# A change to a kernel

A Trainium2 kernel in Tile for eight cores. Each change is traced through the code before it is run; then its result is given, and at the end why.

## The inputs

From the reference program:

~~~python
kernel_name = 'mk_audio_tower_d1_tok_aud1d1024_r4_793f22'
~~~

The reference program's inputs, by name, type and shape, before any split over the cores:

~~~text
x: bfloat16 [16, 4000]
L0_tok_W_h: bfloat16 [512, 32]
L0_tok_b_h: bfloat16 [512]
L0_tok_W_o: bfloat16 [256, 512]
L0_tok_b_o: bfloat16 [256]
L0_tok_W_r: bfloat16 [256, 32]
L0_tok_b_r: bfloat16 [256]
L0_attn_W_dq: bfloat16 [256, 64]
L0_attn_W_uq: bfloat16 [64, 256]
L0_attn_W_dkv: bfloat16 [256, 64]
L0_attn_W_uk: bfloat16 [64, 256]
L0_attn_W_uv: bfloat16 [64, 256]
L0_attn_W_o: bfloat16 [256, 256]
L0_ffn_router_w: bfloat16 [256, 8]
L0_ffn_router_b: bfloat16 [8]
L0_ffn_w1: bfloat16 [8, 256, 1024]
L0_ffn_b1: bfloat16 [8, 1024]
L0_ffn_w2: bfloat16 [8, 1024, 256]
L0_ffn_b2: bfloat16 [8, 256]
~~~

## The kernel

This version passes the check below.

~~~python
import concourse.bass as bass
import concourse.tile as tile
from concourse import mybir
from concourse.replica_groups import get_cc_xor_peer_info
BF = mybir.dt.bfloat16
F32 = mybir.dt.float32
F16 = mybir.dt.float16
I32 = mybir.dt.int32
U32 = mybir.dt.uint32
U16 = mybir.dt.uint16
ACT = mybir.ActivationFunctionType
ALU = mybir.AluOpType
AX = mybir.AxisListType
ENG = mybir.EngineType
MESH = ("core_a", "core_b", "hbm")
NEG = -1.0e30
T = 125
def input_shard_spec():
    return {"x": (MESH, None)}
def kernel(tc, ins, outs):
    nc = tc.nc
    out = outs[0][:, :, :]
    W = {k.replace("L0_", ""): v[tuple(slice(None) for _ in v.shape)] for k, v in ins.items()}
    def after(later, earlier):
        tc.add_manual_dep(later.ins, earlier.ins.name,
                          mybir.DependencyInfo(mybir.DependencyClass.NoSync, mybir.DependencyReason.DATA),
                          reason="issue order")
        return later
    with tc.tile_pool(name="const", bufs=1) as cp, \
            tc.tile_pool(name="work", bufs=2) as wp, \
            tc.tile_pool(name="hid", bufs=4) as hp, \
            tc.tile_pool(name="big", bufs=2) as bp, \
            tc.tile_pool(name="ps", bufs=8, space=bass.MemoryType.PSUM) as pp:
        pid = nc.partition_id()
        xin = cp.tile([T, 4, 16], BF, name="xin")
        nc.sync.dma_start(out=xin[:], in_=W["x"].flatten().rearrange("(t p f) -> p t f", t=4, p=T))
        wh_n = cp.tile([128, 4, 32], BF, name="wh_n")
        nc.scalar.dma_start(out=wh_n[:], in_=W["tok_W_h"].rearrange("(i p) f -> p i f", p=128))
        whT = cp.tile([34, 512], BF, name="whT")
        nc.sync.dma_start(out=whT[32:33, :], in_=W["tok_b_h"].unsqueeze(0))
        wo_n = cp.tile([128, 2, 512], BF, name="wo_n")
        nc.scalar.dma_start(out=wo_n[:], in_=W["tok_W_o"].rearrange("(i p) f -> p i f", p=128))
        wr_n = cp.tile([128, 2, 32], BF, name="wr_n")
        nc.sync.dma_start(out=wr_n[:], in_=W["tok_W_r"].rearrange("(i p) f -> p i f", p=128))
        wrT = cp.tile([34, 256], BF, name="wrT")
        nc.sync.dma_start(out=wrT[32:33, :], in_=W["tok_b_o"].unsqueeze(0))
        nc.sync.dma_start(out=wrT[33:34, :], in_=W["tok_b_r"].unsqueeze(0))
        wd = cp.tile([128, 2, 128], BF, name="wd")
        nc.sync.dma_start(out=wd[:, :, 0:64], in_=W["attn_W_dq"].rearrange("(c p) f -> p c f", p=128))
        nc.sync.dma_start(out=wd[:, :, 64:128], in_=W["attn_W_dkv"].rearrange("(c p) f -> p c f", p=128))
        wu = cp.tile([128, 256], BF, name="wu")
        nc.sync.dma_start(out=wu[0:64, :], in_=W["attn_W_uq"])
        nc.sync.dma_start(out=wu[64:128, :], in_=W["attn_W_uk"])
        wv = cp.tile([128, 256], BF, name="wv")
        nc.sync.dma_start(out=wv[64:128, :], in_=W["attn_W_uv"])
        wo2 = cp.tile([128, 4, 256], BF, name="wo2")
        wo_src = W["attn_W_o"].rearrange("(g j d) f -> j d g f", g=4, j=4)
        wo2_fill = nc.vector.memset(wo2[:], 0.0)
        for j in range(4):
            nc.sync.dma_start(out=wo2[32 * j:32 * j + 16, :, :], in_=wo_src[j])
        rw = cp.tile([128, 2, 8], BF, name="rw")
        nc.sync.dma_start(out=rw[:], in_=W["ffn_router_w"].rearrange("(c p) f -> p c f", p=128))
        rb = cp.tile([128, 8], BF, name="rb")
        nc.sync.dma_start(out=rb[:], in_=W["ffn_router_b"].partition_broadcast(128))
        b1n = cp.tile([8, 1024], BF, name="b1n")
        nc.sync.dma_start(out=b1n[:], in_=W["ffn_b1"])
        b2r = cp.tile([128, 8, 256], BF, name="b2r")
        nc.sync.dma_start(out=b2r[:].rearrange("p e f -> p (e f)"), in_=W["ffn_b2"].flatten().partition_broadcast(128))
        w1 = cp.tile([128, 8, 2, 1024], BF, name="w1")
        w2 = cp.tile([128, 8, 8, 256], BF, name="w2")
        for e in range(8):
            nc.sync.dma_start(out=w1[:, e], in_=W["ffn_w1"][e].rearrange("(c p) f -> p c f", p=128))
            nc.sync.dma_start(out=w2[:, e], in_=W["ffn_w2"][e].rearrange("(c p) f -> p c f", p=128))
        filler = cp.tile([128, 500], BF, name="filler")
        nc.vector.memset(filler[:], 0.0)
        ident = cp.tile([128, 128], BF, name="ident")
        nc.gpsimd.memset(ident[:], 1.0)
        nc.gpsimd.affine_select(out=ident[:], in_=ident[:], pattern=[[-1, 128]], compare_op=ALU.is_equal,
                                fill=0.0, base=0, channel_multiplier=1)
        xcT = cp.tile([34, 500], BF, name="xcT")
        after(wo2_fill, nc.vector.memset(xcT[:], 1.0))
        maskS = cp.tile([T, T], BF, name="maskS")
        nc.vector.memset(maskS[:], 0.0)
        nc.gpsimd.affine_select(out=maskS[:], in_=maskS[:], pattern=[[-1, T]], compare_op=ALU.is_ge,
                                fill=NEG, base=0, channel_multiplier=1)
        maskT = cp.tile([T, T], BF, name="maskT")
        nc.vector.memset(maskT[:], 0.0)
        last_select = nc.gpsimd.affine_select(out=maskT[:], in_=maskT[:], pattern=[[1, T]], compare_op=ALU.is_ge,
                                              fill=NEG, base=0, channel_multiplier=-1)
        onecol = cp.tile([128, 4, 32], F32, name="onecol_src")
        nc.vector.memset(onecol[:], 0.0)
        nc.vector.memset(onecol[:, :, 16:17], 1.0)
        ones32 = cp.tile([T, 32], BF, name="ones32")
        nc.vector.memset(ones32[:], 1.0)
        epsc = cp.tile([128, 1], F32, name="epsc")
        nc.vector.memset(epsc[:], 1e-5)
        wuq = cp.tile([128, 4, 4, 32], BF, name="wuq")
        mpad = cp.tile([T, 4, 4, 128], BF, name="mpad")
        vpad = cp.tile([T, 4, 16, 32], BF, name="vpad")
        for t_ in (wuq, mpad, vpad):
            after(nc.gpsimd.memset(t_[:], 0.0), last_select)
        indic = cp.tile([128, 1], F32, name="indic")
        indb = cp.tile([128, 128], BF, name="indb")
        nc.vector.tensor_mul(indb[:], ident[:], onecol[:].rearrange("p a b -> p (a b)"))
        nc.vector.tensor_reduce(out=indic[:], in_=indb[:], axis=AX.X, op=ALU.add)
        def warm(n):
            fbank = bank([128, 512])
            for _ in range(n):
                nc.tensor.matmul(fbank[:, 0:500], lhsT=filler[:, 0:128], rhs=filler[:], start=True, stop=True)
        def bank(shape, dt=F32):
            return pp.tile(shape, dt, name="bank_b" if dt == BF else "bank_f", tag="bank")
        table_silu = nc.scalar.preload_act_table_set("silu_and_others")
        with tc.manual_schedule(engines={ENG.PE}):
            warm(7)
            pt = bank([128, 512], BF)
            for i in range(4):
                nc.tensor.transpose(pt[0:32, i * 128:(i + 1) * 128], wh_n[:, i, :], ident[:])
            nc.vector.tensor_copy(whT[0:32, :], pt[0:32, 0:512])
            pt = bank([128, 512], BF)
            for t in range(4):
                nc.tensor.transpose(pt[0:16, t * 128:t * 128 + T], xin[:, t, :], ident[0:T, 0:T])
            nc.vector.tensor_copy(xcT[0:16, :].rearrange("p (t q) -> p t q", t=4),
                                  pt[0:16, :].rearrange("p (t q) -> p t q", t=4)[:, :, 0:T])
            woT = cp.tile([128, 4, 256], BF, name="woT")
            for i in range(2):
                pt = bank([128, 512], BF)
                for c in range(4):
                    nc.tensor.transpose(pt[:, c * 128:(c + 1) * 128], wo_n[:, i, c * 128:(c + 1) * 128], ident[:])
                nc.vector.tensor_copy(woT[:, :, i * 128:(i + 1) * 128], pt[:].rearrange("p (c f) -> p c f", c=4))
            hidT = cp.tile([128, 4, 500], BF, name="hidT")
            for c in range(4):
                ph = bank([128, 512])
                nc.tensor.matmul(ph[:, 0:500], lhsT=whT[0:33, c * 128:(c + 1) * 128], rhs=xcT[0:33, :],
                                 start=True, stop=True)
                silu = after(nc.scalar.activation(hidT[:, c, :], ph[:, 0:500], ACT.Silu), table_silu)
                if c == 0:
                    pt = bank([128, 256], BF)
                    for i in range(2):
                        nc.tensor.transpose(pt[0:32, i * 128:(i + 1) * 128], wr_n[:, i, :], ident[:])
                    nc.vector.tensor_copy(wrT[0:32, :], pt[0:32, 0:256])
            nc.gpsimd.tensor_copy(wuq[:, :, :, 0:16], wu[:].rearrange("p (g j d) -> p g j d", g=4, j=4))
        table_exp = after(nc.scalar.preload_act_table_set("natural_log_exp_and_others"), silu)
        def act(dst, src, func=ACT.Identity, **kw):
            return after(nc.scalar.activation(dst, src, func, **kw), table_exp)
        hs = cp.tile([T, 4, 256], F32, name="hs")
        parts = [cp.tile([T, 2, 256], BF, name=f"part{n}") for n in range(2)]
        xn = cp.tile([T, 4, 256], BF, name="xn")
        x2n = cp.tile([T, 4, 256], BF, name="x2n")
        x2T = cp.tile([128, 500, 2], BF, name="x2T")
        xnT = [cp.tile([128, 2, 250], BF, name=f"xnT{b}") for b in range(2)]
        cT = [cp.tile([128, 250], BF, name=f"cT{b}") for b in range(2)]
        QT = [cp.tile([128, 4, 250], BF, name=f"QT{b}") for b in range(2)]
        KT = [cp.tile([128, 4, 250], BF, name=f"KT{b}") for b in range(2)]
        oTs = [cp.tile([128, 4, 250], BF, name=f"oT{b}") for b in range(2)]
        PTs = [(bp.tile([128, 4, 4, 250], BF, name="big")[0:T], cp.tile([T, 4, 4, T], BF, name=f"PT1_{b}")) for b in range(2)]
        mview = mpad[:].rearrange("p t g (j r) -> p t j g r", r=32)
        def normalise_rows(srcs, dst):
            return scale_rows(srcs, dst, *row_moments(srcs)[0:2])
        def row_moments(srcs):
            n = len(srcs)
            mv = wp.tile([T, 2, 2], F32, name="mv")
            for i, src in enumerate(srcs):
                st = wp.tile([T, 6], F32, name="st")
                nc.vector.bn_stats(st[:], src)
                aggr = nc.vector.bn_aggr(mv[:, i, :], st[:])
            rstd = wp.tile([T, 2], F32, name="rstd")
            act(rstd[:, 0:n], mv[:, 0:n, 1], ACT.Ln, bias=epsc[0:T, :])
            final = act(rstd[:, 0:n], rstd[:, 0:n], ACT.Exp, scale=-0.5)
            return mv, rstd, aggr, final
        def scale_rows(srcs, dst, mv, rstd):
            for i, src in enumerate(srcs):
                last = nc.vector.tensor_scalar(dst[:, i, :], src, mv[:, i, 0:1], rstd[:, i:i + 1], ALU.subtract, ALU.mult)
            return last
        def transpose_rows(src, dstT, n):
            pt = bank([128, 2, n, 128], BF)
            for i in range(n):
                for c in range(2):
                    nc.tensor.transpose(pt[:, c, i, 0:T], src[:, i, c * 128:(c + 1) * 128], ident[0:T, 0:T])
            act(dstT.rearrange("p c (i q) -> p c i q", i=n), pt[:, :, :, 0:T])
        phs = []
        def tokens():
            phs.extend(bank([T, 256]) for _ in range(4))
            def part(c, ts):
                for t in ts:
                    if c < 0:
                        nc.tensor.matmul(phs[t][:], lhsT=xcT[0:34, t * T:(t + 1) * T], rhs=wrT[0:34, :], start=True, stop=False)
                    else:
                        nc.tensor.matmul(phs[t][:], lhsT=hidT[:, c, t * T:(t + 1) * T], rhs=woT[:, c, :], start=False, stop=(c == 3))
            for c, ts in [(-1, range(4))] + [(c, (0, 1)) for c in range(3)] + [(0, (2,)), (3, (0, 1)), (0, (3,))] + [(c, (2, 3)) for c in range(1, 4)]:
                part(c, ts)
            for b in range(2):
                normal = normalise_rows([phs[2 * b + i][:] for i in range(2)], xn[:, 2 * b:2 * b + 2, :])
            return normal
        def keep_tokens(b, behind):
            for t in range(2 * b, 2 * b + 2):
                after(act(hs[:, t, :], phs[t][:]), behind)
            if b == 1:
                nc.gpsimd.tensor_copy(parts[0][:], hs[:, 2:4])
                nc.gpsimd.tensor_sub(parts[1][:], hs[:, 2:4], parts[0][:])
        def project(b):
            transpose_rows(xn[:, 2 * b:2 * b + 2, :], xnT[b][:], 2)
            yield
            pc = bank([128, 250])
            for c in range(2):
                nc.tensor.matmul(pc[:], lhsT=wd[:, c, :], rhs=xnT[b][:, c, :], start=(c == 0), stop=(c == 1))
            keep_tokens(b, act(cT[b][:], pc[:]))
            yield
            for a in range(2):
                pq, pk = bank([128, 512]), bank([128, 512])
                for p_, r in ((pq, slice(0, 64)), (pk, slice(64, 128))):
                    for g in (2 * a, 2 * a + 1):
                        nc.tensor.matmul(p_[:, (g % 2) * 250:(g % 2) * 250 + 250],
                                         lhsT=wuq[r, g].rearrange("p j d -> p (j d)"), rhs=cT[b][r, :],
                                         start=True, stop=True)
                qd, kd = (t_[b][:, 2 * a:2 * a + 2, :].rearrange("p g q -> p (g q)") for t_ in (QT, KT))
                if b == 0:
                    nc.vector.tensor_copy(qd, pq[:, 0:500])
                else:
                    act(qd, pq[:, 0:500])
                act(kd, pk[:, 0:500], bias=indic[:])
                yield
        def values(b):
            for t in range(2 * b, 2 * b + 2):
                pv = bank([T, 256])
                nc.tensor.matmul(pv[:], lhsT=cT[b][64:128, (t % 2) * T:(t % 2 + 1) * T], rhs=wv[64:128, :], start=True, stop=True)
                act(vpad[:, t, :, 0:16], pv[:].rearrange("p (h d) -> p h d", h=16))
        def scores(gs, jp, n, moff, mask, lhs, rhs, ps):
            ps += [bank([T, 512]) for _ in range(2)]
            for jj in range(2):
                dst = ps[jj][:, 0:500].rearrange("p (g k) -> p g k", k=n)
                nc.tensor.matmul(dst[:, :, moff:moff + T], lhsT=ident[0:T, 0:T],
                                 rhs=mask[:].unsqueeze(1).to_broadcast([T, len(gs), T]),
                                 start=True, stop=False, skip_group_check=True)
            yield False
            for gi, g in enumerate(gs):
                for jj in range(2):
                    j = jp * 2 + jj
                    nc.tensor.matmul(ps[jj][:, gi * n:(gi + 1) * n], lhsT=lhs(j, g), rhs=rhs(j, g),
                                     start=False, stop=True, skip_group_check=True)
                if g != gs[-1]:
                    yield False
            ps[:] = [p[:, 0:500].rearrange("p (g k) -> p g k", k=n) for p in ps]
        def units(*gens):
            gens = list(gens)
            while gens:
                gens = [g_ for g_ in gens if not next(g_)]
        A, G01, G23 = [0, 1, 2, 3], [0, 1], [2, 3]
        def max_units(b, jp):
            for qt, gs in ((1, G01), (0, A), (1, G23)) if b == 0 else ((0, A), (1, G01), (1, G23)):
                t, nk = 2 * b + qt, (T if qt == 0 else 250)
                ps = []
                yield from scores(gs, jp, nk, nk - T, maskS,
                                  lambda j, g: QT[b][32 * j:32 * j + 32, g, qt * T:(qt + 1) * T],
                                  lambda j, g: KT[b][32 * j:32 * j + 32, g, 0:nk], ps)
                for jj in range(2):
                    nc.vector.tensor_reduce(out=mview[:, t, 2 * jp + jj, gs[0]:gs[-1] + 1, 16], in_=ps[jj],
                                            axis=AX.X, op=ALU.max, negate=True)
                yield True
        def put_max(b, qt, gs, on_act=False):
            t, g0, g1 = 2 * b + qt, gs[0], gs[-1] + 1
            pm = bank([128, 4, T])
            qsl = QT[b][:, g0:g1, qt * T:(qt + 1) * T]
            if on_act:
                nc.tensor.matmul(pm[:, g0:g1, :], lhsT=ident[:], rhs=qsl, start=True, stop=False, skip_group_check=True)
            for g in gs:
                nc.tensor.matmul(pm[:, g, :], lhsT=mpad[:, t, g, :], rhs=ident[0:T, 0:T], start=not on_act, stop=True,
                                 skip_group_check=True)
            if on_act:
                return act(qsl, pm[:, g0:g1, :])
            return nc.vector.tensor_add(qsl, qsl, pm[:, g0:g1, :])
        def prob_units(b, jp):
            for kt, gs in ((0, G01), (0, G23), (1, A)):
                nq, q0 = (250, 0) if kt == 0 else (T, T)
                ps = []
                yield from scores(gs, jp, nq, 0, maskT,
                                  lambda j, g: KT[b][32 * j:32 * j + 32, g, kt * T:(kt + 1) * T],
                                  lambda j, g: QT[b][32 * j:32 * j + 32, g, q0:q0 + nq], ps)
                for jj in range(2):
                    act(PTs[b][kt][:, gs[0]:gs[-1] + 1, 2 * jp + jj, :], ps[jj], ACT.Exp, scale=0.25)
                yield True
        OS = {}
        def weigh(b, a, kt):
            if kt == 0:
                OS[b, a] = ([bank([128, 512]) for _ in range(2)], {})
            os_, first = OS[b, a]
            for s in (1, 0):
                for g in range(2):
                    c0 = g * 250 + (125 if kt else 0)
                    nq = T if kt else 250
                    for j in range(4):
                        i = nc.tensor.matmul(os_[s][32 * j:32 * j + 32, c0:c0 + nq],
                                             lhsT=vpad[:, 2 * b + kt, 8 * a + 4 * g + j, :] if s == 0 else ones32[:],
                                             rhs=PTs[b][kt][:, 2 * a + g, j, :], start=(s, j) not in first, stop=True,
                                             skip_group_check=True, tile_position=(0, 32 * j))
                        if (s, j) in first:
                            after(i, first[s, j])
                        else:
                            first[s, j] = i
        def divide(b, a, q0=0, q1=250, behind=None):
            o_, r_ = (p[:, 0:500].rearrange("p (g q) -> p g q", g=2)[:, :, q0:q1] for p in OS[b, a][0])
            rs = wp.tile([128, 2, 250], F32, name="rs")
            if behind is not None:
                after(nc.vector.reciprocal(rs[:], r_), behind)
            else:
                act(rs[:, :, q0:q1], r_, ACT.Ln)
                act(rs[:, :, q0:q1], rs[:, :, q0:q1], ACT.Exp, scale=-1.0)
            nc.vector.tensor_mul(oTs[b][:, 2 * a:2 * a + 2, q0:q1], o_, rs[:, :, q0:q1])
        def weigh_tile(b, h):
            OS[b, h] = [bank([128, 512]) for _ in range(2)]
            for s in (1, 0):
                for g in range(4):
                    for kt in range(h + 1):
                        for j in range(4):
                            i = nc.tensor.matmul(OS[b, h][s][32 * j:32 * j + 32, g * T:(g + 1) * T],
                                                 lhsT=vpad[:, 2 * b + kt, 4 * g + j, :] if s == 0 else ones32[:],
                                                 rhs=PTs[b][kt][:, g, j, (h - kt) * T:(h - kt + 1) * T], start=(g + kt == 0), stop=(kt == h),
                                                 skip_group_check=True, tile_position=(0, 32 * j))
                            if g + kt == 0:
                                first[j] = i
                            elif kt == 0:
                                after(i, first[j])
        first = {}
        def divide_tile(b, h):
            o_, r_ = (p[:, 0:500] for p in OS[b, h])
            rs = wp.tile([128, 2, 250], F32, name="rs")[:].rearrange("p g q -> p (g q)")
            act(rs, r_, ACT.Ln)
            act(rs, rs, ACT.Exp, scale=-1.0)
            nc.vector.tensor_mul(oTs[b][:, :, h * T:(h + 1) * T], *(v.rearrange("p (g q) -> p g q", g=4) for v in (o_, rs)))
        prs = {}
        def residual(t):
            prs[t] = bank([T, 256])
            for n in range(2):
                nc.tensor.matmul(prs[t][:], lhsT=ident[0:T, 0:T], rhs=parts[n][:, t % 2, :], start=(n == 0), stop=False, skip_group_check=True)
        moments = {}
        def out_proj(ts):
            for t in ts:
                summed = t in prs
                pr = prs[t] if summed else bank([T, 256])
                for g in range(4):
                    nc.tensor.matmul(pr[:], lhsT=oTs[t // 2][:, g, t % 2 * T:(t % 2 + 1) * T], rhs=wo2[:, g, :],
                                     start=(g == 0 and not summed), stop=(g == 3), skip_group_check=True)
                if not summed:
                    nc.vector.tensor_add(hs[:, t, :], hs[:, t, :], pr[:])
            if summed:
                moments[t] = row_moments([prs[t][:]])
            else:
                normalise_rows([hs[:, t, :] for t in ts], x2n[:, ts[0]:ts[-1] + 1, :])
        def scale_sum(t):
            return scale_rows([prs[t][:]], x2n[:, t:t + 1, :], *moments[t][0:2])
        def keep_sum(t):
            after(act(hs[:, t, :], prs[t][:]), moments[3][3])
        def norm2(ts):
            transpose_rows(x2n[:, ts[0]:ts[-1] + 1, :], x2T[:, ts[0] * T:(ts[-1] + 1) * T, :].rearrange("p q c -> p c q"), len(ts))
        lg = cp.tile([T, 4, 8], F32, name="lg")
        top = cp.tile([T, 4, 8], F32, name="top")
        topi = cp.tile([T, 4, 8], U32, name="topi")
        topf = cp.tile([T, 4, 2], F32, name="topf")
        pick = cp.tile([T, 4, 2, 8], F32, name="pick")
        both = cp.tile([T, 4, 8], BF, name="both")
        ex = cp.tile([T, 4, 10], F32, name="ex")
        last_exp = []
        picked = []
        def iota(shape, pattern, cm, dt, name, base=0):
            t_ = cp.tile(shape, dt, name=name)
            after(nc.gpsimd.iota(t_[:], pattern, base=base, channel_multiplier=cm, allow_small_or_imprecise_dtypes=True), last_select)
            return t_
        def route(ts):
            n_t, sl = len(ts), slice(ts[0], ts[-1] + 1)
            early = nc.gpsimd if ts[0] == 0 else nc.vector
            pl = bank([T, n_t, 8])
            for i, t in enumerate(ts):
                for c in range(2):
                    nc.tensor.matmul(pl[:, i, :], lhsT=x2T[:, t * T:(t + 1) * T, c], rhs=rw[:, c, :], start=(c == 0), stop=(c == 1))
            nc.vector.tensor_add(lg[:, sl, :], pl[:], rb[0:T, :].unsqueeze(1).to_broadcast([T, n_t, 8]))
            for t in ts:
                nc.vector.max(top[:, t, :], lg[:, t, :])
            for t in ts:
                nc.vector.max_index(topi[:, t, :], top[:, t, :], lg[:, t, :])
            nc.vector.tensor_copy(topf[:, sl, :], topi[:, sl, 0:2])
            nc.vector.tensor_tensor(pick[:, sl], iota8[:].unsqueeze(1).unsqueeze(1).to_broadcast([T, n_t, 2, 8]),
                                    topf[:, sl, :].unsqueeze(3).to_broadcast([T, n_t, 2, 8]), ALU.is_equal)
            picked.append(nc.vector.tensor_add(both[:, sl, :], pick[:, sl, 0, :], pick[:, sl, 1, :]))
            yield
            pr = bank([T, n_t, 8])
            nc.tensor.matmul(pr[:], lhsT=tri[:], rhs=both[:, sl, :], start=True, stop=False, skip_group_check=True)
            prev = [(t, slice(0, n_t), n_t) for t in range(ts[0])] + [(ts[0], slice(1, 2), 1)] * (n_t - 1)
            for n, (t, cols, w) in enumerate(prev):
                nc.tensor.matmul(pr[:, cols, :], lhsT=ones[:], rhs=both[:, t, :].unsqueeze(1).to_broadcast([T, w, 8]),
                                 start=False, stop=(n == len(prev) - 1), skip_group_check=True)
            place01 = wp.tile([T, n_t, 2], F32, name=f"place01_{n_t}")
            nc.vector.scalar_tensor_tensor(place01[:], both[:, sl, 0:2], -1000.0, pr[:, :, 0:2], ALU.mult, ALU.add)
            for i in range(n_t):
                early.tensor_scalar(hot01[:, 0, ts[0] + i, :], iota128m[:], place01[:, i, 0:1], None, ALU.is_equal)
            prod = wp.tile([T, n_t, 2, 8], F32, name=f"prod{n_t}")
            nc.vector.tensor_mul(prod[:], pick[:, sl], pr[:].unsqueeze(2).to_broadcast([T, n_t, 2, 8]))
            nc.vector.tensor_reduce(out=rank[:, 2 * ts[0]:2 * ts[-1] + 2], in_=prod[:].rearrange("p t k e -> p (t k) e"), axis=AX.X, op=ALU.add)
            if ts[0] == 0:
                yield
            for n in range(2 * ts[0], 2 * ts[-1] + 2):
                after(nc.vector.tensor_scalar(spot[:, n, :], iota128[:], rank[:, n:n + 1], None, ALU.is_equal), picked[-1])
            for i in range(n_t):
                nc.gpsimd.tensor_scalar(hot01[:, 1, ts[0] + i, :], iota128m[:], place01[:, i, 1:2], None, ALU.is_equal)
            nc.gpsimd.tensor_mul(ptok[:, sl], pick[:, sl], tokoff[:, sl].unsqueeze(2).unsqueeze(3).to_broadcast([T, n_t, 2, 8]))
            nc.vector.tensor_sub(ex[:, sl, 0:8], lg[:, sl, :], top[:, sl, 0:1].to_broadcast([T, n_t, 8]))
            nc.vector.tensor_sub(ex[:, sl, 8:10], top[:, sl, 0:2], top[:, sl, 0:1].to_broadcast([T, n_t, 2]))
            last_exp.append(act(ex[:, sl, :], ex[:, sl, :], ACT.Exp))
            yield
        NX = 7
        NT = 8 + NX
        rank = cp.tile([T, 8], F32, name="rank")
        spot = cp.tile([T, 8, 128], F16, name="spot")
        ptok = cp.tile([T, 4, 2, 8], F16, name="ptok")
        pgate = cp.tile([T, 4, 2, 8], F16, name="pgate")
        gate2 = cp.tile([T, 4, 2], F32, name="gate2")
        tok16 = [cp.tile([128, 8, 8], F16, name=f"tok16_{i}") for i in range(2)]
        slot_tok = [cp.tile([128, 8], F32, name=f"slot_tok{i}") for i in range(2)]
        slot_gate = [cp.tile([128, 8], F32, name=f"slot_gate{i}") for i in range(2)]
        idx = [cp.tile([128, 8, 8], U16, name=f"idx{i}") for i in range(2)]
        NF = NT - 2
        te = cp.tile([1, 9], I32, name="te")
        b1s = cp.tile([128, 8, 8], F32, name="b1s")
        b1x = cp.tile([128, 8, 8], F32, name="b1x")
        xspot = cp.tile([T, 8, 128], F16, name="xspot")
        xcols = cp.tile([T, 8, 16], F16, name="xcols")
        hot01 = cp.tile([T, 2, 4, 128], BF, name="hot01")
        acc = []
        def place(i, spots, cols, n_cols):
            pt = bank([128, n_cols])
            for n in range(8):
                nc.tensor.matmul(pt[:], lhsT=spots[:, n, :], rhs=cols(n), start=(n == 0), stop=(n == 7))
            nc.vector.tensor_mul(tok16[i][:], block[:].unsqueeze(2).to_broadcast([128, 8, 8]),
                                 pt[:, 0:8].unsqueeze(1).to_broadcast([128, 8, 8]))
            yield
            pi = bank([128, 8, 8])
            nc.tensor.matmul(pi[:].rearrange("p c s -> p (c s)"), lhsT=fold[:].rearrange("p r l -> p (r l)"),
                             rhs=tok16[i][:].rearrange("p c s -> p (c s)"), start=True, stop=True)
            nc.vector.tensor_copy(idx[i][:], pi[:].rearrange("p c s -> p s c"))
            nc.vector.tensor_copy(slot_tok[i][:], pt[:, 0:8])
            if n_cols > 8:
                nc.vector.tensor_copy(slot_gate[i][:], pt[:, 8:16])
        def place_gates(i, spots, gates):
            pt = bank([128, 8])
            for n in range(8):
                nc.tensor.matmul(pt[:], lhsT=spots[:, n, :], rhs=gates(n), start=(n == 0), stop=(n == 7))
            nc.vector.tensor_copy(slot_gate[i][:], pt[:])
        def bias_columns(dst, pick_e):
            pb = bank([128, 8, 8])
            for f in range(8):
                nc.tensor.matmul(pb[:, f, :], lhsT=b1n[:, f * 128:(f + 1) * 128], rhs=pick_e, start=True, stop=True)
            nc.vector.tensor_copy(dst[:], pb[:])
        def gates():
            den = wp.tile([T, 4], F32, name="den")
            nc.vector.tensor_reduce(out=den[:], in_=ex[:, :, 0:8], axis=AX.X, op=ALU.add)
            nc.vector.reciprocal(den[:], den[:])
            nc.vector.tensor_mul(gate2[:], ex[:, :, 8:10], den[:].unsqueeze(2).to_broadcast([T, 4, 2]))
            nc.vector.tensor_mul(pgate[:], pick[:], gate2[:].unsqueeze(3).to_broadcast([T, 4, 2, 8]))
            place_gates(0, spot, lambda n: pgate[:, n // 2, n % 2, :])
        def overflow():
            pn = bank([8, 1])
            for t in range(4):
                nc.tensor.matmul(pn[:], lhsT=both[:, t, :], rhs=ones[:, 0:1], start=(t == 0), stop=(t == 3))
            over = wp.tile([8, 3], F32, name="over")
            nc.vector.tensor_scalar(over[:], thr[:], pn[:], None, ALU.is_lt)
            more = wp.tile([8, 1], F32, name="more")
            nc.vector.tensor_reduce(out=more[:], in_=over[:], axis=AX.X, op=ALU.add)
            ub = wp.tile([8, 8], BF, name="ub")
            nc.vector.tensor_scalar(ub[:], upper[:], more[:], None, ALU.mult)
            yield
            pstart = bank([T, 8])
            nc.tensor.matmul(pstart[:], lhsT=ones[0:8, :], rhs=ub[:], start=True, stop=True)
            pse = bank([8, 1])
            nc.tensor.matmul(pse[:], lhsT=ub[:], rhs=ones[0:8, 0:1], start=True, stop=True)
            starts = wp.tile([8, 2], F32, name="starts")
            nc.vector.tensor_copy(starts[:, 0:1], pse[:])
            nc.vector.tensor_add(starts[:, 1:2], starts[:, 0:1], more[:])
            lt = wp.tile([8, 8], F32, name="lt")
            nc.vector.tensor_scalar(lt[:], iota8e[:], starts[:, 1:2], None, ALU.is_lt)
            ohe = wp.tile([8, 8], BF, name="ohe")
            nc.vector.scalar_tensor_tensor(ohe[:], iota8e[:], starts[:, 0:1], lt[:], ALU.is_ge, ALU.mult)
            yield
            pe_ = bank([1, 9])
            nc.tensor.matmul(pe_[:, 0:8], lhsT=evec[:], rhs=ohe[:], start=True, stop=True)
            nc.tensor.matmul(pe_[:, 8:9], lhsT=ones[0:8, 0:1], rhs=ohe[:, NF - 8:NF - 7], start=True, stop=True)
            nc.vector.tensor_copy(te[:], pe_[:])
            bias_columns(b1x, ohe[:])
            prod = wp.tile([T, 8, 8], F32, name="prodx")
            nc.vector.tensor_mul(prod[:].rearrange("p (t k) e -> p t k e", k=2), pick[:],
                                 pstart[:].unsqueeze(1).unsqueeze(1).to_broadcast([T, 4, 2, 8]))
            tile_of = wp.tile([T, 8], F32, name="tile_of")
            nc.vector.tensor_reduce(out=tile_of[:], in_=prod[:], axis=AX.X, op=ALU.add)
            q = wp.tile([T, 3, 8], F32, name="q")
            for i in range(3):
                nc.vector.tensor_scalar(q[:, i, :], rank[:], 128.0 * (i + 1), None, ALU.is_ge)
            q12 = wp.tile([T, 8], F32, name="q12")
            nc.vector.tensor_add(q12[:], q[:, 1, :], q[:, 2, :])
            nc.vector.tensor_add(tile_of[:], tile_of[:], q12[:])
            nc.vector.tensor_add(q12[:], q12[:], q[:, 0, :])
            spare = wp.tile([T, 8], F32, name="spare")
            nc.vector.scalar_tensor_tensor(spare[:], q12[:], -128.0, rank[:], ALU.mult, ALU.add)
            low = wp.tile([T, 8], F32, name="low")
            nc.vector.tensor_scalar(low[:], q[:, 0, :], -1000.0, 1000.0, ALU.mult, ALU.add)
            nc.vector.tensor_add(spare[:], spare[:], low[:])
            yield
            for n in range(4):
                nc.vector.tensor_scalar(xspot[:, n, :], iota128[:], spare[:, n:n + 1], None, ALU.is_equal)
            yield
            for n in range(4, 8):
                nc.vector.tensor_scalar(xspot[:, n, :], iota128[:], spare[:, n:n + 1], None, ALU.is_equal)
            tile_hot = wp.tile([T, 8, 8], F16, name="tile_hot")
            nc.vector.tensor_tensor(tile_hot[:], iota8[:].unsqueeze(1).to_broadcast([T, 8, 8]),
                                    tile_of[:].unsqueeze(2).to_broadcast([T, 8, 8]), ALU.is_equal)
            nc.vector.tensor_mul(xcols[:, :, 0:8].rearrange("p (t k) e -> p t k e", k=2), tile_hot[:].rearrange("p (t k) e -> p t k e", k=2),
                                 tokoff[:].unsqueeze(2).unsqueeze(3).to_broadcast([T, 4, 2, 8]))
            nc.vector.tensor_mul(xcols[:, :, 8:16], tile_hot[:], gate2[:].rearrange("p t k -> p (t k)").unsqueeze(2).to_broadcast([T, 8, 8]))
            yield
            yield from place(1, xspot, lambda n: xcols[:, n, :], 16)
        hTs, ybs, yb_adds, sels, xgs, regs = {}, {}, {}, {}, {}, {}
        def fetch(s):
            xgs[s] = cp.tile([128, 128, 2], BF, name=f"xg{s}")
            nc.gpsimd.indirect_copy(xgs[s][:], x2T[:], idx[s // 8][:, s % 8, :], i_know_this_is_slow=True)
        def load_dve(s):
            return nc.vector.value_load(te[0:1, s - 8:s - 7], min_val=0, max_val=7)
        def fetch01(e):
            px = bank([128, 2, 128])
            for c in range(2):
                for t in range(4):
                    nc.tensor.matmul(px[:, c, :], lhsT=x2n[:, t, c * 128:(c + 1) * 128], rhs=hot01[:, e, t, :],
                                     start=(t == 0), stop=(t == 3))
            xgs[e] = cp.tile([128, 128, 2], BF, name=f"xg{e}")
            act(xgs[e][:].rearrange("p s c -> p c s"), px[:])
        def up(s, table):
            if s >= 8:
                regs[s] = nc.tensor.value_load(te[0:1, s - 8:s - 7], min_val=0, max_val=7)
                w1x = bp.tile([128, 4, 4, 250], BF, name="big")[:].rearrange("p a b c -> p (a b c)")[:, 0:2048].rearrange("p (c f) -> p c f", c=2)
                copy = nc.vector.tensor_copy(w1x.rearrange("p c f -> p (c f)"), w1[:, bass.ds(load_dve(s), 1), :, :].rearrange("p o c f -> p (o c f)"))
                if s < 11:
                    after(copy, yb_adds[s - 5])
            hT = hp.tile([128, 8, 128], BF, name="hT")
            for half in range(2):
                ph = bank([128, 4, 128])
                for fi in range(4):
                    f = half * 4 + fi
                    for c in range(2):
                        cols = slice(f * 128, (f + 1) * 128)
                        nc.tensor.matmul(ph[:, fi, :],
                                         lhsT=w1[:, s, c, cols] if s < 8 else w1x[:, c, cols],
                                         rhs=xgs[s][:, :, c], start=(c == 0), stop=(c == 1))
                for fi in range(4):
                    f = half * 4 + fi
                    bias = b1s[:, f, s:s + 1] if s < 8 else b1x[:, f, s - 8:s - 7]
                    after(nc.scalar.activation(hT[:, f, :], ph[:, fi, :], ACT.Gelu, bias=bias), table)
            hTs[s] = hT
        def down(s):
            py = bank([128, 256])
            for f in range(8):
                nc.tensor.matmul(py[:], lhsT=hTs[s][:, f, :],
                                 rhs=w2[:, s, f, :] if s < 8 else
                                 w2[:, bass.ds(regs[s], 1), f, :].rearrange("p o f -> p (o f)"), start=(f == 0), stop=(f == 7))
            ybs[s] = hp.tile([128, 256], BF, name="yb")
            b2 = b2r[:, s, :] if s < 8 else b2r[:, bass.ds(load_dve(s), 1), :].rearrange("p o f -> p (o f)")
            yb_adds[s] = nc.vector.tensor_add(ybs[s][:], py[:], b2)
        def select(s):
            sels[s] = hp.tile([128, 500], F16, name="sel")
            i, j = s // 8, s % 8
            t0 = 0 if s < 8 else T
            nc.vector.tensor_scalar(sels[s][:, t0:], iota1000[:, t0:], slot_tok[i][:, j:j + 1], slot_gate[i][:, j:j + 1], ALU.is_equal, ALU.mult)
        def spread(s):
            if s not in sels:
                select(s)
            sel = sels[s]
            for t in range(0 if s < 8 else 1, 4):
                nc.tensor.matmul(acc[t // 2][:, t % 2, :], lhsT=sel[:, t * T:(t + 1) * T], rhs=ybs[s][:], start=(s == 0 and t % 2 == 0),
                                 stop=(s == (7 if t == 0 else NF - 1)), skip_group_check=True)
        def experts():
            table_gelu = after(nc.scalar.preload_act_table_set("gelu_and_others"), last_exp[-1])
            fetch01(0)
            first = place(0, spot, lambda n: ptok[:, n // 2, n % 2, :], 8)
            next(first)
            fetch01(1)
            beyond = overflow()
            up(0, table_gelu)
            next(first, None)
            fetch(2)
            next(beyond)
            up(1, table_gelu)
            gates()
            acc.extend(bank([T, 2, 256]) for _ in range(2))
            next(beyond)
            for s in range(8):
                expert_step(s, table_gelu)
                if s < 5:
                    next(beyond, None)
                if s == 4:
                    for s_ in range(8, NF):
                        fetch(s_)
            return table_gelu
        def expert_step(s, table):
            down(s)
            if s + 3 < 8:
                fetch(s + 3)
            if s + 2 < NF:
                up(s + 2, table)
            spread(s)
        all_ = cp.tile([T, 4, 8, 256], BF, name="every")
        every = [all_[:, t] for t in range(4)]
        def send(cc, pieces):
            for t in dict.fromkeys(p[1] for p in pieces):
                nc.vector.tensor_add(every[t][:, 0, :], hs[:, t, :], acc[t // 2][:, t % 2, :])
            for arm in tc.SwitchCoreId([ENG.Pool]):
                base = arm.logical - arm.logical % 8
                routes = {r: get_cc_xor_peer_info(base + r, r, node_id_4=arm.node_id_4) for r in range(1, 8)}
                r = arm.logical % 8
                if r == 0 and pieces[0][0] == 0:
                    cc.wait_entry_barrier(synchronizes=[])
                for n, t, lo, hi in pieces:
                    if r:
                        cc.remote_dma(every[t][lo:hi, r, :], every[t][lo:hi, 0, :], remote_sem=cc.sems[n], pid=routes[r].peer_pid,
                                      routing_id=routes[r].peer_routing_id, dma_engine_mask=routes[r].peer_dma_mask)
                    else:
                        cc.wait_inc(cc.sems[n], sum(v.peer_dma_mask.bit_count() for v in routes.values()),
                                    acquire=[every[t][lo:hi, 1:8, :]])
        with tc.manual_schedule(engines={ENG.PE}):
            normal = tokens()
            tri = cp.tile([T, T], BF, name="tri")
            ones = cp.tile([T, T], BF, name="ones")
            upper = cp.tile([8, 8], F32, name="upper")
            for t_, v in ((tri, 1.0), (ones, 1.0), (upper, 1.0)):
                after(nc.gpsimd.memset(t_[:], v), last_select)
            for t_, n in ((tri, T), (upper, 8)):
                nc.gpsimd.affine_select(out=t_[:], in_=t_[:], pattern=[[1, n]], compare_op=ALU.is_ge,
                                        fill=0.0, base=-1, channel_multiplier=-1)
            iota8 = iota([T, 8], [[1, 8]], 0, F32, "iota8")
            iota128 = iota([T, 128], [[1, 128]], 0, F16, "iota128")
            iota128m = iota([T, 128], [[1, 128]], 0, F16, "iota128m", base=-1000)
            tokoff = iota([T, 4], [[2 * T, 4]], 2, F32, "tokoff")
            fold = cp.tile([128, 8, 16], F16, name="fold")
            block = cp.tile([128, 8], F16, name="block")
            chosen = cp.tile([128, 8, 16], F16, name="chosen")
            after(nc.gpsimd.memset(chosen[:], 1.0), last_select)
            nc.gpsimd.affine_select(out=chosen[:], in_=chosen[:], pattern=[[-16, 8], [-1, 16]], compare_op=ALU.is_equal,
                                    fill=0.0, base=0, channel_multiplier=1)
            iota8e = iota([8, 8], [[1, 8]], 0, F32, "iota8e")
            iota1000 = iota([128, 500], [[2, 500]], 0, F16, "iota1000")
            thr = iota([8, 3], [[128, 3]], 0, F32, "thr", base=128)
            evec = iota([8, 1], [[0, 1]], 1, BF, "evec")
            warm(7)
            x0, x1 = project(0), project(1)
            for _ in range(2):
                next(x0)
                warm(2)
            (m0, m0_), (m1, m1_) = ([max_units(b, jp) for jp in range(2)] for b in range(2))
            (p0_, p0), (p1, p1_) = ([prob_units(b, jp) for jp in range(2)] for b in range(2))
            with nc.allow_low_precision("zeros and a one"):
                for half in (4, 2, 1):
                    lanes = cp.tile([128, half, 16], F16, name=f"lanes{half}")
                    src = chosen if half == 4 else lanes_
                    nc.gpsimd.tensor_add(lanes[:], src[:, 0:half], src[:, half:2 * half])
                    lanes_ = lanes
                for half in (8, 4, 2, 1):
                    dst = cp.tile([128, 8, half], F16, name=f"blocks{half}") if half > 1 else block[:].unsqueeze(2)
                    src = chosen if half == 8 else blocks
                    nc.gpsimd.tensor_add(dst if half == 1 else dst[:], src[:, :, 0:half], src[:, :, half:2 * half])
                    blocks = dst
            nc.gpsimd.tensor_copy(fold[:], lanes_[:].to_broadcast([128, 8, 16]))
            next(x0)
            warm(2)
            units(m0)
            next(x0)
            warm(1)
            units(m0_)
            next(x1)
            units(m0)
            next(x1)
            units(m0_)
            next(x1)
            put_max(0, 1, G01, on_act=True)
            next(x1)
            put_max(0, 0, A, on_act=True)
            units(m0)
            units(m0_, p0_)
            units(m1, p0)
            put_max(0, 1, G23, on_act=True)
            units(m1_, p0_)
            units(m1, p0)
            put_max(1, 0, A, on_act=True)
            units(m1_, p0_)
            values(0)
            units(m1, p0)
            put_max(1, 1, G01, on_act=True)
            units(m1_, p1)
            weigh(0, 0, 0)
            weigh(0, 0, 1)
            divide(0, 0)
            values(1)
            units(p1_)
            weigh(0, 1, 0)
            weigh(0, 1, 1)
            divide(0, 1, behind=put_max(1, 1, G23))
            warm(1)
            units(p1, p1_)
            warm(1)
            units(p1, p1_)
            weigh_tile(1, 0)
            divide_tile(1, 0)
            out_proj([0, 1])
            weigh_tile(1, 1)
            divide_tile(1, 1)
            residual(2)
            out_proj([2])
            residual(3)
            norm2([0, 1])
            warm(1)
            out_proj([3])
            after(scale_sum(2), moments[3][2])
            scale_sum(3)
            warm(1)
            r0, r1 = route([0, 1]), route([2, 3])
            next(r0)
            warm(3)
            norm2([2])
            bias_columns(b1s, ident[0:8, 0:8])
            warm(1)
            norm2([3])
            for t in (2, 3):
                keep_sum(t)
            warm(2)
            next(r0)
            next(r1)
            warm(6)
            next(r0)
            next(r1)
            warm(1)
            table_gelu = experts()
        many = nc.values_load(te[0:1, 8:9], min_val=0, max_val=1)
        ov = out.flatten().rearrange("(r t p d) -> t p r d", r=8, t=4, p=T)
        last = [(2 * t - 1 + i, t, *((0, 64), (64, T))[i]) for t in range(1, 4) for i in range(2)]
        with tc.collective(replica_groups=[list(range(8))], shared_outs=[e_[:, 1:8, :] for e_ in every], sems=7) as cc:
            send(cc, [(0, 0, 0, T)])
            with tc.manual_schedule(engines={ENG.PE}):
                for s in range(8, NF - 2):
                    expert_step(s, table_gelu)
                down(NF - 2)
                for s in (NF - 2, NF - 1):
                    select(s)
                down(NF - 1)
                spread(NF - 2)
            with tc.If(many > 0):
                with tc.manual_schedule(engines={ENG.PE}):
                    for s in range(NF, NT):
                        fetch(s)
                        up(s, table_gelu)
                    for step in (down, spread):
                        for s in range(NF, NT):
                            step(s)
            with tc.manual_schedule(engines={ENG.PE}):
                spread(NF - 1)
            send(cc, last)
        with tc.If(pid == 0):
            nc.sync.dma_start(out=ov[0], in_=every[0])
            nc.scalar.dma_start(out=ov[1:4, :, 0].rearrange("t p d -> p t d"), in_=all_[:, 1:4, 0, :])
            for n, t, lo, hi in last:
                (nc.sync if n % 2 == 1 else nc.scalar).dma_start(out=ov[t][lo:hi, 1:8], in_=every[t][lo:hi, 1:8, :])
~~~

## The check

Each version is built for the chip and then run in the instruction-level simulator with its race detector on. The run must end, and the outputs must be finite and agree with the reference within bounds. A version can fail by a data race, a semaphore race, a deadlock, NaN or inf, wrong values, a read of memory that it has not written, or a refusal by the build. The simulator fills memory that was never written with NaN and refuses most reads of bytes that still belong to an earlier tile. Tile gives a tile its slot at its first write; tiles of one tag take their slots in the order in which the code first writes them, while other ready work may be reordered; a deadlock over slots is found when the kernel is built.

## Change 1, to the kernel above

~~~diff
--- before.py
+++ after.py
@@ -226,7 +226,7 @@
                 act(vpad[:, t, :, 0:16], pv[:].rearrange("p (h d) -> p h d", h=16))
         def scores(gs, jp, n, moff, mask, lhs, rhs, ps):
             ps += [bank([T, 512]) for _ in range(2)]
-            for jj in range(2):
+            for jj in range(2 if mask is not None else 0):
                 dst = ps[jj][:, 0:500].rearrange("p (g k) -> p g k", k=n)
                 nc.tensor.matmul(dst[:, :, moff:moff + T], lhsT=ident[0:T, 0:T],
                                  rhs=mask[:].unsqueeze(1).to_broadcast([T, len(gs), T]),
@@ -236,7 +236,7 @@
                 for jj in range(2):
                     j = jp * 2 + jj
                     nc.tensor.matmul(ps[jj][:, gi * n:(gi + 1) * n], lhsT=lhs(j, g), rhs=rhs(j, g),
-                                     start=False, stop=True, skip_group_check=True)
+                                     start=mask is None, stop=True, skip_group_check=True)
                 if g != gs[-1]:
                     yield False
             ps[:] = [p[:, 0:500].rearrange("p (g k) -> p g k", k=n) for p in ps]
@@ -272,11 +272,16 @@
             for kt, gs in ((0, G01), (0, G23), (1, A)):
                 nq, q0 = (250, 0) if kt == 0 else (T, T)
                 ps = []
-                yield from scores(gs, jp, nq, 0, maskT,
+                yield from scores(gs, jp, nq, 0, maskT if kt else None,
                                   lambda j, g: KT[b][32 * j:32 * j + 32, g, kt * T:(kt + 1) * T],
                                   lambda j, g: QT[b][32 * j:32 * j + 32, g, q0:q0 + nq], ps)
                 for jj in range(2):
                     act(PTs[b][kt][:, gs[0]:gs[-1] + 1, 2 * jp + jj, :], ps[jj], ACT.Exp, scale=0.25)
+                if kt == 0:
+                    for jj in range(2):
+                        diag = PTs[b][0][:, gs[0]:gs[-1] + 1, 2 * jp + jj, 0:T]
+                        nc.gpsimd.affine_select(out=diag, in_=diag, pattern=[[0, len(gs)], [1, T]], compare_op=ALU.is_ge,
+                                                fill=0.0, base=0, channel_multiplier=-1)
                 yield True
         OS = {}
         def weigh(b, a, kt):
~~~

### Trace

1. The hunks in order.
 - Hunk 1, `scores`: the mask matmul loop becomes `range(2 if mask is not None else 0)`. It touches the two `bank` tiles in `ps`.
 - Hunk 2, `scores`: the score matmul's flag becomes `start=mask is None`. Same banks.
 - Hunk 3, `prob_units`: passes `maskT if kt else None`, and for kt=0 adds two `nc.gpsimd.affine_select` calls in place on `PTs[b][0][..., 0:T]`, before `yield True`.

2. Callers. `max_units` passes `maskS` every time, so its loop runs twice and its start stays False, as before. `prob_units` with kt=1 passes `maskT`: unchanged. Only kt=0 (G01, then G23) differs. With None, `mask[:]` is never evaluated because the loop body does not run, and `yield False` still occurs.

3. PSUM flags. Does a second start=True in one bank ruin the first result? For kt=0, n=250 and gs has two entries. Bank ps[jj] receives gi=0 into columns 0:250 and gi=1 into 250:500, each one complete matmul with start=True. The Trainium skill's PSUM page says the start flag clears bits over the bank, not data, and nothing accumulates later. Columns 0:250 keep their values. All 500 columns that the Exp reads are written, on partitions 0..124, so no stale data is read.

4. Row tiles. The operands sit at partitions 32j. Bank ps[0] gets only j=2·jp and ps[1] only j=2·jp+1, so two different row tiles do not write one bank. Closed by `j = jp * 2 + jj`.

5. Slot order. First writes of `ps` move from the first generator step to the second. Could the `bank` order cross? In `units(m1_, p0_)`: m1_ writes two banks with masks; p0_ calls bank() but writes nothing; m1_ issues g0 scores; p0_ issues g0 scores into its two banks. First-write order is m, m, p, p, as before. Each `units` call ends when every generator has returned True, so no further tile intervenes. In `units(p1, p1_)` on kt=0 both write at step two, p1's pair first. Four live banks at most from this; no cycle.

6. Mask geometry. `maskT` keeps q − p ≥ 0 by `pattern=[[1, T]]`, `channel_multiplier=-1`. The new select has `[[0, len(gs)], [1, T]]`, so its value is 0·g + q − p, with keys on partitions. Point p=3, q=2 gives −1 and is filled 0.0; p=3, q=3 is kept. Columns 125:250 are the later queries, which see every key, and were unmasked before. Same entries zeroed.

7. Operand legality. `diag` is [125, 2, 125] bf16 in SBUF, steps 1000 and 1 along the row, and two free dims match two pattern terms. GpSimd touches SBUF only, not PSUM. Input and output name the same partition and element, so each Q7 core stays within its own sixteen partitions; no cross-core read arises from the neighbouring Pool instructions.

8. Can Exp overflow on entries no longer suppressed? Row 16 of QT holds minus the maximum over permitted keys, and KT row 16 holds 1 from `indic`. A forbidden key can give a positive difference, scaled by 0.25. Overflow in fp32 needs a gap near 355 on a 16-term product of projections of normalised rows; the weight draws are not printed, but such a size is improbable. An infinity there would be selected away, not multiplied.

9. Does any reader precede the select? For b=0, p0_ and p0 each take their three units between `units(m0_, p0_)` and the third `units(m1, p0)`, before `weigh(0, 0, 0)`. For b=1, unit 1 is at `units(m1_, p1)` and `units(p1_)`, units 2 and 3 in the two `units(p1, p1_)` calls, before `weigh_tile(1, 0)`. Each select is traced before its yield, so Exp→select→matmul are tracked dependencies with semaphores. `weigh_tile(1, 1)` takes columns 125:250 of kt=0, not touched by the select.

10. Pool queue and slots. Sixteen selects join Pool, each depending on one Exp; none depends on a later Pool instruction. The `big` slots are reused by `w1x` only in `up(s>=8)`, traced after all of these accesses. Time grows, no cycle appears.

11. Forecast. Kept scores are the same sums and masked ones are exactly zero in both forms. The riskiest access is the in-place select between Exp and the weighing matmuls, closed by its position before `yield True`. The remaining doubt is the size of unmasked exponents and the zero pattern step. A pass is expected.

Verdict before the run: it passes the check (chance of passing: 90 in 100).

### Result

The version produced NaN or inf.

~~~text
concourse.bass_interp.WorkerFailure: Worker process crashed during simulation: 1 (exit code 1), 2 (exit code 1), 3 (exit code 1), 4 (exit code 1), 5 (exit code 1), 6 (exit code 1), 7 (exit code 1), 8 (exit code 1)
Worker 1 raised bass_rust.NonfiniteError: dt.float32@bank_f_550_set:[[512, 125], [1, 500]]_acted has 5 nonfinite elements, 0.008%
(The other workers' errors are in this exception's `raised`, and on stderr.)
~~~

## Trying a fix

The message reports 5 nonfinite values in the result of an activation on `bank_f_550_set`: 125 partitions by 500 columns, so 62,500 values, of which 5 are 0.008%. That shape fits `act(..., ps[jj], ACT.Exp, scale=0.25)` at kt=0, likely its input. `maskT if kt else None` removes `NEG` before Exp. Row 16 subtracts the maximum over permitted keys only, so a forbidden key may exceed it without bound; above about 355, a quarter of the gap overflows fp32. The later `affine_select` comes too late, and step 8 wrongly dismissed that size. The repair must bound diagonal exponents before Exp without the mask matmul. A VectorE minimum on `ps[jj]` columns 0:T does so; a bound of 256 leaves permitted scores unchanged. Both kt=0 units share this line; kt=1 and `max_units` keep masks.

~~~diff
--- before.py
+++ after.py
@@ -277,4 +277,6 @@
                                   lambda j, g: QT[b][32 * j:32 * j + 32, g, q0:q0 + nq], ps)
                 for jj in range(2):
+                    if kt == 0:
+                        nc.vector.tensor_scalar(ps[jj][:, :, 0:T], ps[jj][:, :, 0:T], 256.0, None, ALU.min)
                     act(PTs[b][kt][:, gs[0]:gs[-1] + 1, 2 * jp + jj, :], ps[jj], ACT.Exp, scale=0.25)
                 if kt == 0:
~~~

The clamp limits the diagonal exponent to 64, and exp(64), about 6e27, is finite in fp32 and bf16; the select then zeroes every forbidden entry. Permitted scores stay near or below zero, so they are unchanged. Sixteen fp32 in-place VectorE writes are added to existing banks, each between its matmuls and its Exp, with no new tile. The remaining risks are the unexercised in-place minimum and a later fault in the Pool selects hidden by this stop. Chance of passing: 85 in 100.

The patched version passed the check.

The run confirms that bounding the diagonal before Exp removes the nonfinite values; it does not show how large the forbidden scores were, and the patched version was not run on a chip. The patch cures the overflow, leaves the kt=0 mask matmuls out and keeps the selects. It changes no entry that survives the select: what it removes is the infinity between Exp and the select. It gives up the direct step from PE to Exp, since each kt=0 Exp now also waits for VectorE. Passing `maskT` at kt=0 again would be another place to mend, at the cost of the change.

## Why change 1 failed

A subtracted maximum bounds the exponent only for the entries that it covers. `max_units` reduces scores under `maskS`, `put_max` adds the negated result into row 16 of QT, and `bias=indic[:]` makes row 16 of KT one, so only permitted keys are covered. Before the change the `maskT` matmul added about -1e30 to the other entries, and Exp gave 0 for them.

On a chip the infinities would sit in `diag` only until `fill=0.0` replaced them, before any weighing matmul reads them, so only the checker objects (not run).

The trace in hindsight. Step 8 went wrong. It asked the right question and found the threshold, then closed it with "such a size is improbable" and "An infinity there would be selected away, not multiplied". The first part set a guess about weights in place of a bound. The early queries have the fewest permitted keys; query 0 subtracts its own score alone. The exact magnitudes are not printed, but the loss of the bound is.

The second part looked only at outputs, while the check also fails on a nonfinite value produced on the way, at the Exp, before the select on that Exp's output runs.

Step 11 repeated the error by comparing final zeros and treating the exponent size as a residual doubt. Steps 6 and 9 hold on recount: the select zeroes the same entries as the mask, and it comes before each weighing. The patched version keeps both and adds only the missing bound.

To carry over. When a causal mask is moved from before Exp to a select after it, check whether the subtracted maximum covers the newly unmasked entries; if it covers permitted keys only and nothing else bounds the others, Exp can overflow, and the simulator rejects the infinity even where a later select discards it.
